# Transformer block with differential attention, decay scan and ternary-weight feed-forward

A Trainium2 kernel in raw Bass, and a series of changes to it. Each change is traced through the code, then its result is given.

The kernel works through 4096 tokens in eight blocks of 512, in two phases, with one hand-written instruction stream per engine and semaphores between the streams. In phase A TensorE transposes four x tiles per block through the PSUM tensor `ps_t`, makes twelve 128-feature projections of q, k and v in the two banks of `ps_f`, and weaves in the attention scores and mixes of earlier blocks, which use `ps_s` and `ps_o`. Beside these, a slice of the feed-forward weights is loaded into `w_in`, reduced to ternary values by ScalarE, VectorE and GPSIMD, transposed through `ps_t` and stored to DRAM by way of `w_st`. Phase B reads the attention results back and runs the output projection, the decay scan, the norms and the feed-forward layers. Each semaphore counts up over the whole run, so `at(i, per, k)` is the count that stands for step `k` of block `i`.

## The inputs

The reference program's inputs, by name, type and shape:

~~~text
x: float32 [16, 256, 512]
ctx_2048: float32 [16, 256, 512]
L0_attn_Wq: float32 [512, 512]
L0_attn_Wk: float32 [512, 512]
L0_attn_Wv: float32 [512, 512]
L0_attn_Wo: float32 [512, 512]
L0_attn_bo: float32 [512]
L0_attn_lq1: float32 [16]
L0_attn_lq2: float32 [16]
L0_attn_lk1: float32 [16]
L0_attn_lk2: float32 [16]
L0_xattn_decay: float32 [1, 16, 1]
L0_ffn_W_fc: float32 [2048, 512]
L0_ffn_W_proj: float32 [512, 2048]
~~~

## The kernel

This version passes the check below. Parts that the changes do not touch are left out, as marked.

~~~python
from contextlib import ExitStack
import concourse.bass as bass
from concourse import mybir
import numpy as np
F32 = mybir.dt.float32
F32R = mybir.dt.float32r
BF16 = mybir.dt.bfloat16
I32 = mybir.dt.int32
ALU = mybir.AluOpType
ACT = mybir.ActivationFunctionType
AX = mybir.AxisListType.X
P = 128
B, S, D = 16, 256, 512
T = B * S
SB = 512
NSB = T // SB
TT = SB // P
KC = D // P
H = 16
HD = D // H
QD = HD // 2
LANES = P // H
G = SB // LANES
HID = 2048
HC = HID // P
WGROUP = 64
FMAX = float(np.finfo(np.float32).max)
FEPS = float(np.finfo(np.float32).eps)
LN_EPS = 1e-5
LAM_INIT = 0.8 - 0.6 * float(np.exp(-0.3 * 12))
QSCALE = float(QD) ** -0.5
SCAN_SCALE = 2.0 ** -20
SCAN_CLAMP = 2.0 ** 59
SCAN_VAR_MAX = FMAX / D * SCAN_SCALE ** 2
RSQRT_MAGIC = 1597463007.0
RSQRT_STEPS = 10
def at(i, per, k):
    return i * per + k
def later(i):
    return not (isinstance(i, int) and i == 0)
def weight_rows(m, ap):
    return ap.rearrange("p (x s) -> p s x", s=2) if m < 2 else ap.rearrange("p (s x) -> p s x", s=2)
def program(nc, x_in, ctx_in, wq, wk, wv, wo, bo, lq1, lq2, lk1, lk2, decay, w_fc, w_proj, out):
# ... lines 44 to 48 left out
    q_scr = nc.dram_tensor("q_scr", [NSB, D, SB], F32, kind="Internal").ap()
    k_scr = nc.dram_tensor("k_scr", [NSB, D, SB], F32, kind="Internal").ap()
    v_scr = nc.dram_tensor("v_scr", [NSB, D, SB], F32, kind="Internal").ap()
    d_scr = nc.dram_tensor("d_scr", [P, H * G], F32, kind="Internal").ap()
    o_scr = nc.dram_tensor("o_scr", [NSB, D, SB], F32, kind="Internal").ap()
    wo_scr = nc.dram_tensor("wo_scr", [2, P, KC, D], F32, kind="Internal").ap()
    w1_scr = nc.dram_tensor("w1_scr", [P, KC, HID], F32, kind="Internal").ap()
    w2_scr = nc.dram_tensor("w2_scr", [P, HC, D], F32, kind="Internal").ap()
    with ExitStack() as stack:
        def sem(name):
            return stack.enter_context(nc.semaphore(name))
# ... lines 60 to 63 left out
        def restart():
            for r in "xyzc":
                spot[r] = region[r]
        def sb(r, name, shape, dt):
            size = int(np.prod(shape[1:])) * (2 if dt == BF16 else 4)
            where = spot[r]
            spot[r] += (size + 31) // 32 * 32
            return nc.alloc_sbuf_tensor_at(name, shape, dt, offset=where)
# ... lines 72 to 142 left out
        ps_f = stack.enter_context(nc.psum_tensor("ps_f", [P, 2, 512], F32))
        ps_s = stack.enter_context(nc.psum_tensor("ps_s", [P, 4, 512], F32))
        ps_o = stack.enter_context(nc.psum_tensor("ps_o", [P, 512], F32))
        ps_t = stack.enter_context(nc.psum_tensor("ps_t", [P, 512], F32))
# ... lines 147 to 202 left out
        O_STEPS = 2 + RSQRT_STEPS
        N_STEPS_LN = 2 + RSQRT_STEPS
        N_STEPS = 3 + RSQRT_STEPS
        M_STEPS = 1 + RSQRT_STEPS
        def weight_part(m, k, w, part):
            dst = w[:, m, k, :] if m < 3 else wo_st[:, part, k, :]
            return dst.rearrange("p (s x) -> p s x", s=2)
        def rsqrt(step, y, x, t1, t2):
            step(nc.vector.tensor_scalar(y.bitcast(I32), x.bitcast(I32), -0.5, RSQRT_MAGIC, ALU.mult, ALU.add))
            for _ in range(3):
                step(nc.vector.tensor_tensor(t1, y, y, ALU.mult))
                step(nc.vector.scalar_tensor_tensor(out=t2, in0=t1, scalar=-0.5, in1=x, op0=ALU.mult, op1=ALU.mult))
                step(nc.vector.scalar_tensor_tensor(out=y, in0=t2, scalar=1.5, in1=y, op0=ALU.add, op1=ALU.mult))
        CUTS_2 = [0, 6, 15, 24, 33, 42, 47, 52, 58, 64]
        CUTS_1 = [0, 0, 6, 12, 18, 24, 30, 36, 42, 48, 54, 59, 64]
        CUTS_M = [0, 5, 10, 16, 21, 26, 32, 37, 42, 48, 53, 58, 64]
        W_FIRST = (7, 8)
        W_SECOND = (10, 11)
        def mix_bank(c):
            return ps_s[:, 0, :] if c % 2 == 0 else ps_o[:]
        def phase_a(eng, body):
            for i in range(3):
                body(i, i >= 2, i >= 1, False)
            with eng.Fori(3, NSB) as i:
                body(i, True, True, True)
        LAG = 3
        AT_CTX = [1, 2, 3, 4]
        AT_PROJ = [4, 5, 6, 7]
        AT_SCAN = [9, 10, 11, 12]
        def phase_b(eng, body):
            body(0, True, False)
            with eng.Fori(1, NSB - 1) as i:
                body(i, True, True)
            body(NSB - 1, False, True)
        block = stack.enter_context(nc.Block())
        @block.sync
        def _(sp):
# ... lines 240 to 244 left out
            for q in range(4):
                sp.dma_start(dec[32 * q:32 * (q + 1), :], dec_v[q].to_broadcast([32, KC]),
                             allow_slow_non_contiguous=True).then_inc(dec_ld, 16)
            sp.dma_start(xa[:], x_t[0]).then_inc(xa_ld, 16)
            for part in range(2):
                sp.wait_ge(wtr_hi, 16)
                sp.wait_ge(wtr_lo, 16)
                sp.dma_start(wo_scr[part], wo_st[:, part, :, :].bitcast(F32)).then_inc(wo_wr, 16)
            def hold(*waits):
                for n, (signal, value) in enumerate(waits):
                    if n and not isinstance(value, int):
                        sp.sem_inc(passed, 1)
                    sp.wait_ge(signal, value)
            def f_written(i, chunks):
                return [(f_wr[n % 3], at(i, 64, 16 * (n // 3 + 1))) for n in chunks]
            def q_load(i, s):
                for t in range(LANES):
                    sp.dma_start(qbd[H * t:H * (t + 1), t, :, :],
                                 q_scr[i, s * 256:(s + 1) * 256, t * G:(t + 1) * G].rearrange("(a d) g -> d a g", d=QD)
                                 ).then_inc(qbd_ld, 16)
            def k2_load(i):
                for t in range(LANES):
                    sp.dma_start(k2[H * t:H * (t + 1), :, :],
                                 k_scr[i, :, t * G:(t + 1) * G].rearrange("(h d) g -> d h g", d=QD)
                                 ).then_inc(k2_ld, 16)
            def v2_load(i):
                hold(*([(av_ps, at(i, 4, 0))] if later(i) else []),
                     *f_written(i, (9, 10, 11)))
                for t in range(LANES):
                    sp.dma_start(v2[H * t:H * (t + 1), :, :],
                                 v_scr[i, :, t * G:(t + 1) * G].rearrange("(h e) g -> h e g", e=HD)
                                 ).then_inc(v2_ld, 16)
            def first_half_load(i):
                hold((s_ps, at(i, 4, 0)) if later(i) else (zeroed, 2), *f_written(i, (0, 1, 5, 6, 7)))
                q_load(i, 0)
                k2_load(i)
            def second_half_load(i):
                hold((s_ps, at(i, 4, 2)), *f_written(i, (2, 3)))
                q_load(i, 1)
            def diff_move(i):
                hold((s_diff, at(i, 2, 2)))
                sp.dma_start(d_scr, diff[:].rearrange("p h g -> p (h g)")).then_inc(d_wr, 16)
                hold((d_wr, at(i, 16, 16)))
                for t in range(LANES):
                    sp.dma_start(dbd[H * t:H * (t + 1), t, :, :],
                                 d_scr[H * t:H * (t + 1), :].rearrange("a (h g) -> h a g", g=G)
                                 ).then_inc(dbd_ld, 16)
            def o_write(i):
                hold((o_done, i + 1))
                for t in range(LANES):
                    sp.dma_start(o_scr[i, :, t * G:(t + 1) * G].rearrange("(a e) g -> a e g", e=HD),
                                 o_sb[H * t:H * (t + 1), :, :]).then_inc(o_wr, 16)
            def body(i, do_2, do_1, do_o, last=False):
                if do_2:
                    v2_load(i - 2)
                if later(i):
                    hold((wt_ps, at(i, 4, 0)))
                sp.dma_start(w_in[:].rearrange("p (r d) -> p r d", d=D), fc_t[i]).then_inc(wt_ld, 16)
                if not last:
                    hold((xt_ps, at(i, 4, 4)))
                    sp.dma_start(xa[:], x_t[i + 1]).then_inc(xa_ld, 16)
                if do_1:
                    first_half_load(i - 1)
                if do_o:
                    o_write(i - 3)
                if do_2:
                    diff_move(i - 2)
                if do_1:
                    second_half_load(i - 1)
                hold((wt_ps, at(i, 4, 2)))
                sp.dma_start(w_in[:].rearrange("p (b n) -> p b n", b=4), proj_t[i]).then_inc(wt_ld, 16)
                for r in range(2):
                    hold((wt_ev, at(i, 4, r + 1)))
                    sp.dma_start(w1_scr[:, :, bass.ds(i * 256 + r * P, P)],
                                 w_st[:, r, :].rearrange("p (k h) -> p k h", k=KC)).then_inc(wt_wr[r], 16)
                for r in range(2):
                    hold((wt_ev, at(i, 4, r + 3)))
                    sp.dma_start(w2_scr[:, bass.ds(i * 2 + r, 1), :],
                                 w_st[:, r:r + 1, :]).then_inc(wt_wr[r], 16)
            for i in range(3):
                body(i, i >= 2, i >= 1, False)
            with sp.Fori(3, NSB - 1) as i:
                body(i, True, True, True)
            body(NSB - 1, True, True, True, last=True)
            hold((f_ps, at(NSB, 12, 0)), *f_written(NSB - 1, (9, 10, 11)), *((w, at(NSB, 32, 0)) for w in wt_wr),
                 (wo_wr, 32), (o_wr, 128))
            sp.dma_start(cx[:], ctx_t[0]).then_inc(cx_ld, 16)
            sp.dma_start(ot[:], o_scr[0].rearrange("(c p) t -> p c t", p=P)).then_inc(ot_ld, 16)
            sp.dma_start(woh[:].bitcast(F32), wo_scr[0]).then_inc(wo_ld, 16)
            sp.dma_start(wol[:].bitcast(F32), wo_scr[1]).then_inc(wo_ld, 16)
            sp.dma_start(bob[:], bo.rearrange("(a n) -> a n", a=1).to_broadcast([P, D])).then_inc(bo_ld, 16)
# ... lines 336 to 340 left out
            def load_first(i):
                sp.dma_start(ot[:], o_scr[i].rearrange("(c p) t -> p c t", p=P)).then_inc(ot_ld, 16)
                sp.dma_start(cx[:], ctx_t[i]).then_inc(cx_ld, 16)
            second_half_load(NSB - 1)
            v2_load(NSB - 1)
            hold((s_ps, at(NSB, 4, 0)))
            sp.dma_start(w1[:].bitcast(F32), w1_scr).then_inc(w1_ld, 16)
            o_write(NSB - 2)
            diff_move(NSB - 1)
            hold((ot_hi, 1), (ot_lo, 1), (cx_ps, TT))
            load_first(1)
            hold((x2_done, TT))
            sp.dma_start(xb[:], x_t[1]).then_inc(xb_ld, 16)
            hold((av_ps, at(NSB, 4, 0)))
            sp.dma_start(w2[:].bitcast(F32), w2_scr).then_inc(w2_ld, 16)
            o_write(NSB - 1)
            def body_b(i, prep, fin):
# ... lines 358 to 369 left out
            body_b(NSB - 1, False, True)
            hold((o2_done, at(NSB, TT, 0)))
            sp.dma_start(out_t[NSB - 1], res[:]).then_inc(out_wr, 16)
            sp.wait_ge(out_wr, 16 * NSB)
        @block.tensor
        def _(pe):
            pe.wait_ge(id_set, 2)
            pe.wait_ge(wraw_ld, 64)
            for n in range(16):
# ... lines 379 to 381 left out
                for c in range(KC):
                    last = nc.tensor.transpose(ps_s[:, n % 4, c * P:(c + 1) * P],
                                               w_raw[:, n // 4, c, (n % 4) * P:(n % 4 + 1) * P], ident[:])
                last.then_inc(wtr_ps, 1)
            pe.wait_ge(wtr_hi, 16)
            pe.wait_ge(wtr_lo, 16)
            def x_transpose(i, t):
                if t == 0:
                    pe.wait_ge(xa_ld, at(i, 16, 16))
                    if later(i):
                        pe.wait_ge(wt_ev, at(i, 4, 0))
                else:
                    pe.wait_ge(xt_hi, at(i, TT, t))
                    pe.wait_ge(xt_lo, at(i, TT, t))
                for k in range(KC):
                    last = nc.tensor.transpose(ps_t[:, k * P:(k + 1) * P], xa[:, t, k * P:(k + 1) * P], ident[:])
                last.then_inc(xt_ps, 1)
            def project(i, n, beside):
                if n >= 2 or later(i):
                    pe.wait_ge(f_ev, at(i, 12, n - 1))
                if n == 0:
                    pe.wait_ge(xt_hi, at(i, TT, TT))
                    pe.wait_ge(xt_lo, at(i, TT, TT))
                cols = slice((n % 4) * P, (n % 4 + 1) * P)
                for k in range(KC):
                    for w, xx in ((wh, xth), (wh, xtl), (wl, xth)):
                        last = nc.tensor.matmul(ps_f[:, n % 2, :], w[:, n // 4, k, cols], xx[:, k, :],
                                                start=(k == 0 and xx is xth and w is wh),
                                                stop=(k == KC - 1 and w is wl))
                    if k == KC - 1:
                        last.then_inc(f_ps, 1)
                    beside(k)
            def scores(i, c, first, end):
                if first == 0:
                    if c % 2 == 0:
                        pe.wait_ge(qbd_ld, at(i, 256, 128 * (c // 2 + 1)))
                    if c == 0:
                        pe.wait_ge(k2_ld, at(i, 128, 128))
                    if c >= 2 or later(i):
                        pe.wait_ge(s_y, at(i, 4, c - 1))
                    if c == 2 and later(i):
                        pe.wait_ge(av_cp, at(i, 4, 0))
                        pe.wait_ge(av_sq, at(i, 4, 0))
                bank = ps_s[:, 2 * (c % 2):2 * (c % 2) + 2, :].rearrange("p b (g h) -> p (b g) h", h=2 * H)
                for g in range(first, end):
                    gg = (c % 2) * (G // 2) + g
                    last = nc.tensor.matmul(bank[:, g, :], qbd[:, :, :, gg].rearrange("p a b -> p (a b)"),
                                            k2[:, :, gg], start=True, stop=True)
                if end == G // 2:
                    last.then_inc(s_ps, 1)
            def mix(i, c, first, end):
                if first == 0:
                    if c == 0:
                        pe.wait_ge(dbd_ld, at(i, 128, 128))
                        pe.wait_ge(v2_ld, at(i, 128, 128))
                        if isinstance(i, int) and i == NSB - 2:
                            pe.wait_ge(y_done, TT)
                        if isinstance(i, int) and i == NSB - 1:
                            pe.wait_ge(xx_hi, TT)
                            pe.wait_ge(xx_lo, TT)
                        if isinstance(i, int) and i == NSB - 1:
                            pe.wait_ge(s_y, at(NSB, 4, -1))
                        else:
                            pe.wait_ge(s_y, at(i + 1, 4, 1))
                    if c >= 2 or later(i):
                        pe.wait_ge(av_cp, at(i, 4, c - 1))
                        pe.wait_ge(av_sq, at(i, 4, c - 1))
                for g in range(first, end):
                    gg = c * (G // 4) + g
                    last = nc.tensor.matmul(mix_bank(c)[:, g * HD:(g + 1) * HD],
                                            dbd[:, :, :, gg].rearrange("p a b -> p (a b)"), v2[:, :, gg],
                                            start=True, stop=True)
                if end == G // 4:
                    last.then_inc(av_ps, 1)
            def w_transpose(i, u, r):
                if u == 0 and r == 0:
                    pe.wait_ge(xt_hi, at(i, TT, TT))
                    pe.wait_ge(xt_lo, at(i, TT, TT))
                else:
                    pe.wait_ge(wt_ev, at(i, 4, 2 * u + r))
                pe.wait_ge(wt_qs, at(i, 2, u + 1))
                for k in range(4):
                    if u == 0:
                        src = w_in[:, r * D + k * P:r * D + (k + 1) * P]
                    else:
                        src = w_in[:, k * 256 + r * P:k * 256 + (r + 1) * P]
                    last = nc.tensor.transpose(ps_t[:, k * P:(k + 1) * P], src, ident[:])
                last.then_inc(wt_ps, 1)
            def woven_scores(i, half, first, end):
                for c in range(2):
                    a, b = max(first - 32 * c, 0), min(end - 32 * c, 32)
                    if a < b:
                        scores(i, 2 * half + c, a, b)
            def woven_mix(i, first, end):
                mix(i, first // 16, first % 16, (end - 1) % 16 + 1)
            def body(i, do_2, do_1, do_o):
                for t in range(TT):
                    if do_2:
                        woven_scores(i - 2, 1, CUTS_2[t], CUTS_2[t + 1])
                    x_transpose(i, t)
                if do_2:
                    woven_scores(i - 2, 1, CUTS_2[TT], CUTS_2[TT + 1])
                for n in range(12):
                    def beside(k):
                        if n == 0 and do_2:
                            woven_scores(i - 2, 1, CUTS_2[TT + 1 + k], CUTS_2[TT + 2 + k])
                        if 6 <= n <= 8 and do_1:
                            part = 4 * (n - 6) + k
                            woven_scores(i - 1, 0, CUTS_1[part], CUTS_1[part + 1])
                        if n >= 9 and do_2:
                            part = 4 * (n - 9) + k
                            woven_mix(i - 2, CUTS_M[part], CUTS_M[part + 1])
                    project(i, n, beside)
                    if n in W_FIRST:
                        w_transpose(i, 0, W_FIRST.index(n))
                    if n in W_SECOND:
                        w_transpose(i, 1, W_SECOND.index(n))
            phase_a(pe, body)
            def ctx_transpose(i, t):
                if t == 0:
                    pe.wait_ge(cx_ld, at(i, 16, 16))
                    if not later(i):
                        pe.wait_ge(wt_ev, at(NSB, 4, 0))
                    elif not (isinstance(i, int) and i == 1):
                        pe.wait_ge(m_step, at(i - 2, M_STEPS, 1))
                else:
                    pe.wait_ge(cx_sq, at(i, TT, t))
                for k in range(KC):
                    last = nc.tensor.transpose(ps_t[:, k * P:(k + 1) * P], cx[:, t, k * P:(k + 1) * P], ident[:])
                last.then_inc(cx_ps, 1)
            def out_project(i, t):
                if t == 0:
                    pe.wait_ge(ot_hi, i + 1)
                    pe.wait_ge(ot_lo, i + 1)
                    if not later(i):
                        pe.wait_ge(wo_ld, 32)
                        pe.wait_ge(av_cp, at(NSB - 2, 4, 0))
                        pe.wait_ge(av_sq, at(NSB - 2, 4, 0))
                else:
                    pe.wait_ge(y_done, at(i, TT, t))
                rows = slice(t * P, (t + 1) * P)
                for k in range(KC):
                    for a, w in ((oth, woh), (oth, wol), (otl, woh)):
                        last = nc.tensor.matmul(ps_o[:, :], a[:, k, rows], w[:, k, :],
                                                start=(k == 0 and w is woh and a is oth),
                                                stop=(k == KC - 1 and a is otl))
                last.then_inc(op_ps, 1)
            def scan_transpose(i, t):
                if t == 0:
                    pe.wait_ge(cx_sq, at(i, TT, TT))
                    pe.wait_ge(scanned, at(i, 8, 8))
                else:
                    pe.wait_ge(z_done, at(i, TT, t))
                for k in range(KC):
                    last = nc.tensor.transpose(ps_t[:, k * P:(k + 1) * P], kv[:, k, t * P:(t + 1) * P], ident[:])
                last.then_inc(rs_ps, 1)
            def x2_transpose(i, t):
                bank = (ps_t, ps_o)[t % 2]
# ... lines 540 to 547 left out
                for k in range(KC):
                    last = nc.tensor.transpose(bank[:, k * P:(k + 1) * P], x2n[:, t, k * P:(k + 1) * P], ident[:])
                last.then_inc(xx_ps, 1)
            def up(i, j):
                if j == 0:
# ... lines 553 to 556 left out
                for k in range(KC):
                    for xx in (x2h, x2l):
                        last = nc.tensor.matmul(ps_f[:, j % 2, :], w1[:, k, j * P:(j + 1) * P], xx[:, k, :],
                                                start=(k == 0 and xx is x2h), stop=(k == KC - 1 and xx is x2l))
                last.then_inc(f1_ps, 1)
            def down(i, j):
                pe.wait_ge(hh_done, at(i, HC, j + 1))
# ... lines 564 to 566 left out
                for t in range(TT):
                    for a in (hh, hl):
                        last = nc.tensor.matmul(ps_s[:, t, :], a[:, j % 4, t * P:(t + 1) * P], w2[:, j, :],
                                                start=(j == 0 and a is hh), stop=(j == HC - 1 and a is hl))
                last.then_inc(f2_ps, 1)
            def mean_square(i):
                if not later(i):
# ... lines 574 to 577 left out
                for t in range(TT):
                    last = nc.tensor.matmul(ps_t[:, t:t + 1], h_acc[:, t * P:(t + 1) * P], ones[:],
                                            start=True, stop=True)
                last.then_inc(ms_ps, 1)
            for c in (2, 3):
                scores(NSB - 2, c, 0, G // 2)
# ... lines 584 to 624 left out
        def _(act):
            act.wait_ge(lam_step, 2)
            nc.scalar.activation(lexp[:], lsum[:], ACT.Exp).then_inc(lam_exp, 1)
            for n in range(16):
                act.wait_ge(wtr_ps, n + 1)
                m, k = n // 4, n % 4
                nc.scalar.activation(weight_part(m, k, wh, 0), weight_rows(m, ps_s[:, k, :]), ACT.Copy,
                                     scale=QSCALE if m == 0 else 1.0).then_inc(wtr_hi, 1)
            def x_upper(i, t):
                act.wait_ge(xt_ps, at(i, TT, t + 1))
                if t == 0 and later(i):
                    act.wait_ge(f_ps, at(i, 12, 0))
                nc.scalar.activation(xth[:, :, t * P:(t + 1) * P], ps_t[:].rearrange("p (k t) -> p k t", k=KC),
                                     ACT.Copy).then_inc(xt_hi, 1)
            def f_copy(i, n):
                act.wait_ge(f_ps, at(i, 12, n + 1))
                if n >= 3 or later(i):
                    act.wait_ge(f_wr[n % 3], at(i, 64, 16 * (n // 3)))
                nc.scalar.activation(f_sb[:, n % 3, :], ps_f[:, n % 2, :], ACT.Copy).then_inc(f_ev, 1)
                act.wait_ge(f_ev, at(i, 12, n + 1))
                act.dma_start((q_scr, k_scr, v_scr)[n // 4][i, (n % 4) * P:(n % 4 + 1) * P, :],
                              f_sb[:, n % 3, :]).then_inc(f_wr[n % 3], 16)
            def exps(i, c):
                act.wait_ge(s_sub, at(i, 4, c + 1))
                nc.scalar.activation(sc[:, c % 2, :, :], sc[:, c % 2, :, :], ACT.Exp).then_inc(s_exp, 1)
            def mixed(i, c):
                act.wait_ge(av_ps, at(i, 4, c + 1))
                if c == 0 and later(i):
                    act.wait_ge(o_wr, at(i, 128, 0))
                nc.scalar.activation(o_sb[:, :, c * 16:(c + 1) * 16], mix_bank(c).rearrange("p (g e) -> p e g", e=HD),
                                     ACT.Copy).then_inc(av_cp, 1)
                if c >= 2:
                    act.wait_ge(o_red, at(i, 4, c - 1))
                nc.scalar.activation(o_sq[:, c % 2, :], mix_bank(c), ACT.Square).then_inc(av_sq, 1)
            def w_round(i, u):
                act.wait_ge(wt_ld, at(i, 32, 16 * (u + 1)))
                if u == 1:
                    act.wait_ge(wt_pn, at(i, 2, 1))
                elif later(i):
                    act.wait_ge(wt_pn, at(i, 2, 0))
                nc.scalar.activation(w_b[:], w_in[:], ACT.Copy).then_inc(wt_b, 1)
            def w_copy(i, u, r):
                act.wait_ge(wt_ps, at(i, 4, 2 * u + r + 1))
                if u == 1 or later(i):
                    act.wait_ge(wt_wr[r], at(i, 32, 16 * u))
                nc.scalar.activation(w_st[:, r, :], ps_t[:], ACT.Copy).then_inc(wt_ev, 1)
            def body(i, do_2, do_1, do_o):
                for t in range(TT):
                    x_upper(i, t)
                w_round(i, 0)
                if do_2:
                    exps(i - 2, 2)
                for n in range(12):
                    if do_2 and n >= 9:
                        mixed(i - 2, n - 9)
                    f_copy(i, n)
                    if do_2 and n == 2:
                        exps(i - 2, 3)
                    if n in W_FIRST:
                        w_copy(i, 0, W_FIRST.index(n))
                    if do_1 and n == 6:
                        exps(i - 1, 0)
                    if n == W_FIRST[1]:
                        w_round(i, 1)
                    if do_1 and n == 8:
                        exps(i - 1, 1)
                    if n in W_SECOND:
                        w_copy(i, 1, W_SECOND.index(n))
                if do_2:
                    mixed(i - 2, 3)
            phase_a(act, body)
            def out_upper(i):
                act.wait_ge(ot_ld, at(i, 16, 16))
                if later(i):
                    act.wait_ge(op_ps, at(i, TT, 0))
                nc.scalar.activation(oth[:], ot[:], ACT.Copy).then_inc(ot_hi, 1)
            def ctx_square(i, t):
                act.wait_ge(cx_ps, at(i, TT, t + 1))
                if t == 0 and later(i):
                    act.wait_ge(rs_ps, at(i, TT, 0))
                nc.scalar.activation(kv[:, :, t * P:(t + 1) * P], ps_t[:].rearrange("p (k t) -> p k t", k=KC),
                                     ACT.Square).then_inc(cx_sq, 1)
            def x2_upper(i, t):
                act.wait_ge(xx_ps, at(i, TT, t + 1))
                if t == 0 and later(i):
                    act.wait_ge(f1_ps, at(i, HC, 0))
                nc.scalar.activation(x2h[:, :, t * P:(t + 1) * P],
                                     (ps_t, ps_o)[t % 2][:].rearrange("p (k t) -> p k t", k=KC),
                                     ACT.Copy).then_inc(xx_hi, 1)
            def hidden(i, j):
                act.wait_ge(f1_ps, at(i, HC, j + 1))
                if j >= 1 or later(i):
                    act.wait_ge(h_done, at(i, HC, j))
                nc.scalar.activation(r_sb[:], ps_f[:, j % 2, :], ACT.Relu).then_inc(r_done, 1)
                act.wait_ge(r_done, at(i, HC, j + 1))
                if j >= 4 or later(i):
# ... lines 721 to 743 left out
            def body_b(i, prep, fin):
                for j in range(HC):
# ... lines 746 to 749 left out
                    if prep:
                        if j == 0:
                            out_upper(i + 1)
                        if j in AT_CTX:
                            ctx_square(i + 1, AT_CTX.index(j))
                    if j == 6:
                        act.wait_ge(x2_done, at(i, TT, TT))
                        if fin:
                            act.wait_ge(o1_done, at(i, TT, 0))
                        else:
                            act.wait_ge(o_wr, at(NSB, 128, 0))
                        nc.scalar.activation(x2c[:], x2n[:], ACT.Copy).then_inc(x2_cp, 1)
                if prep:
                    x2_upper(i + 1, 2)
                    x2_upper(i + 1, 3)
                act.wait_ge(f2_ps, at(i, HC, HC))
                if fin:
# ... lines 767 to 771 left out
        def _(v):
# ... lines 773 to 777 left out
            for n in range(16):
# ... lines 779 to 781 left out
                nc.vector.scalar_tensor_tensor(out=weight_part(m, k, wl, 1), in0=weight_rows(m, ps_s[:, k, :]),
                                               scalar=QSCALE if m == 0 else 1.0,
                                               in1=weight_part(m, k, wh, 0).bitcast(F32),
                                               op0=ALU.mult, op1=ALU.subtract).then_inc(wtr_lo, 1)
# ... lines 786 to 788 left out
            nc.vector.tensor_scalar(lam[:], lam[:], LAM_INIT, None, ALU.add).then_inc(lam_step, 1)
            v.wait_ge(lam_step, 4)
            def x_lower(i, t):
                v.wait_ge(xt_ps, at(i, TT, t + 1))
                v.wait_ge(xt_hi, at(i, TT, t + 1))
                cols = slice(t * P, (t + 1) * P)
                nc.vector.tensor_tensor(xtl[:, :, cols], ps_t[:].rearrange("p (k t) -> p k t", k=KC),
                                        xth[:, :, cols].bitcast(F32), ALU.subtract).then_inc(xt_lo, 1)
            def soft_first(i, c):
                y = sc[:, c % 2, :, :]
                mx = row_max[:, c % 2, :]
                bank = ps_s[:, 2 * (c % 2):2 * (c % 2) + 2, :].rearrange("p b (g h) -> p (b g) h", h=2 * H)
                v.wait_ge(s_ps, at(i, 4, c + 1))
                nc.vector.tensor_scalar(y, bank, 0.0, -FMAX, ALU.min, ALU.max).then_inc(s_neg, 1)
                v.wait_ge(s_neg, at(i, 4, c + 1))
                nc.vector.scalar_tensor_tensor(out=y, in0=bank, scalar=0.0, in1=y, op0=ALU.max,
                                               op1=ALU.add).then_inc(s_y, 1)
                v.wait_ge(s_y, at(i, 4, c + 1))
                nc.vector.tensor_reduce(out=mx, in_=y, op=ALU.max, axis=AX).then_inc(s_max, 1)
                v.wait_ge(s_max, at(i, 4, c + 1))
                nc.vector.tensor_scalar(mx, mx, FMAX, None, ALU.min).then_inc(s_cap, 1)
                v.wait_ge(s_cap, at(i, 4, c + 1))
                nc.vector.scalar_tensor_tensor(out=y, in0=y, scalar=FMAX,
                                               in1=mx.unsqueeze(2).to_broadcast([P, G // 2, 2 * H]),
                                               op0=ALU.min, op1=ALU.subtract).then_inc(s_sub, 1)
            def soft_second(i, c):
                s, gh = c // 2, c % 2
                groups = slice(gh * (G // 2), (gh + 1) * (G // 2))
                inv = row_inv[:, c % 2, :]
                v.wait_ge(s_exp, at(i, 4, c + 1))
                nc.vector.tensor_reduce(out=row_sum[:, c % 2, :], in_=sc[:, c % 2, :, :], op=ALU.add,
                                        axis=AX).then_inc(s_sum, 1)
                v.wait_ge(s_sum, at(i, 4, c + 1))
                nc.vector.reciprocal(inv, row_sum[:, c % 2, :]).then_inc(s_inv, 1)
                v.wait_ge(s_inv, at(i, 4, c + 1))
                kept = sc[:, c % 2, :, s * H:(s + 1) * H].rearrange("p g h -> p h g")
                if s == 0:
                    nc.vector.tensor_tensor(p1[:, :, groups], kept, inv.unsqueeze(1).to_broadcast([P, H, G // 2]),
                                            ALU.mult).then_inc(s_lam, 1)
                    v.wait_ge(s_lam, at(i, 4, c + 1))
                    return
                nc.vector.tensor_scalar(inv, inv, lam[:], None, ALU.mult).then_inc(s_lam, 1)
                v.wait_ge(s_lam, at(i, 4, c + 1))
                nc.vector.tensor_tensor(p2[:], kept, inv.unsqueeze(1).to_broadcast([P, H, G // 2]),
                                        ALU.mult).then_inc(s_p2, 1)
                v.wait_ge(s_p2, at(i, 2, gh + 1))
                if gh == 0 and later(i):
                    v.wait_ge(d_wr, 16 * i)
                nc.vector.tensor_tensor(diff[:, :, groups], p1[:, :, groups], p2[:],
                                        ALU.subtract).then_inc(s_diff, 1)
            def square_sum(i, c):
                v.wait_ge(av_sq, at(i, 4, c + 1))
                nc.vector.tensor_reduce(out=o_ms[:, c * 16:(c + 1) * 16],
                                        in_=o_sq[:, c % 2, :].rearrange("p (g e) -> p g e", e=HD), op=ALU.add,
                                        axis=AX).then_inc(o_red, 1)
            def rms_scale(i):
                n = [0]
                def step(ins):
                    n[0] += 1
                    ins.then_inc(o_step, 1)
                    v.wait_ge(o_step, at(i, O_STEPS, n[0]))
# ... lines 850 to 853 left out
                assert n[0] == O_STEPS
                v.wait_ge(av_cp, at(i, 4, 4))
                nc.vector.tensor_tensor(o_sb[:], o_sb[:], o_rs[:].unsqueeze(1).to_broadcast([P, HD, G]),
                                        ALU.mult).then_inc(o_done, 1)
            def w_signs(i, u):
                n = [0]
                def step(ins):
                    n[0] += 1
                    ins.then_inc(wt_step, 1)
                    v.wait_ge(wt_step, at(i, 8, 4 * u + n[0]))
                wb = w_b[:].rearrange("p (q w) -> p q w", w=WGROUP)
                thr = gthr[:].unsqueeze(2).to_broadcast([P, 2 * D // WGROUP, WGROUP])
                v.wait_ge(wt_b, at(i, 2, u + 1))
                if u == 1:
                    v.wait_ge(wt_qs, at(i, 2, 1))
                elif later(i):
                    v.wait_ge(wt_qs, at(i, 2, 0))
                step(nc.vector.tensor_reduce(out=gsum[:], in_=wb, op=ALU.add, axis=AX, apply_absolute_value=True))
                step(nc.vector.tensor_scalar(gscale[:], gsum[:], 1.0 / WGROUP, 1e-8, ALU.mult, ALU.max))
                step(nc.vector.tensor_scalar(gthr[:], gscale[:], 257.0 / 512.0, None, ALU.mult))
                step(nc.vector.tensor_tensor(w_pos[:].rearrange("p (q w) -> p q w", w=WGROUP), wb, thr, ALU.is_gt))
                nc.vector.scalar_tensor_tensor(out=w_neg[:].rearrange("p (q w) -> p q w", w=WGROUP), in0=wb,
                                               scalar=-1.0, in1=thr, op0=ALU.mult, op1=ALU.is_gt).then_inc(wt_pn, 1)
            def body(i, do_2, do_1, do_o):
                for t in range(TT):
                    x_lower(i, t)
                if do_2:
                    soft_first(i - 2, 2)
                if do_o:
                    rms_scale(i - 3)
                if do_2:
                    soft_first(i - 2, 3)
                    soft_second(i - 2, 2)
                    soft_second(i - 2, 3)
                w_signs(i, 0)
                if do_1:
                    soft_first(i - 1, 0)
                    soft_second(i - 1, 0)
                    soft_first(i - 1, 1)
                w_signs(i, 1)
                if do_1:
                    soft_second(i - 1, 1)
                if do_2:
                    for c in range(4):
                        square_sum(i - 2, c)
            phase_a(v, body)
            def out_lower(i):
                v.wait_ge(ot_ld, at(i, 16, 16))
                v.wait_ge(ot_hi, i + 1)
                if later(i):
                    v.wait_ge(op_ps, at(i, TT, 0))
                nc.vector.tensor_tensor(otl[:], ot[:], oth[:].bitcast(F32), ALU.subtract).then_inc(ot_lo, 1)
            def add_projection(i, t):
                v.wait_ge(op_ps, at(i, TT, t + 1))
                v.wait_ge(xb_bias, at(i, TT, t + 1))
                nc.vector.tensor_tensor(xb[:, t, :], ps_o[:], xb[:, t, :], ALU.add).then_inc(y_done, 1)
                v.wait_ge(y_done, at(i, TT, t + 1))
                nc.vector.bn_stats(stats[:, t, :], xb[:, t, :]).then_inc(y_st, 1)
            def norm(i, sem_, per, first, ready, src, dst, done, eps=LN_EPS, scale=None, var_max=None):
                n = [first]
                def step(ins):
                    n[0] += 1
                    ins.then_inc(sem_, 1)
                    v.wait_ge(sem_, at(i, per, n[0]))
# ... lines 918 to 951 left out
            def x2_norm(i):
                if later(i):
                    v.wait_ge(x2_cp, i)
                norm(i, n_step, 2 * N_STEPS, N_STEPS, z_st, xb, x2n, x2_done, eps=LN_EPS * SCAN_SCALE ** 2,
                     var_max=SCAN_VAR_MAX)
            def x2_lower(i, t):
                v.wait_ge(xx_ps, at(i, TT, t + 1))
                v.wait_ge(xx_hi, at(i, TT, t + 1))
                cols = slice(t * P, (t + 1) * P)
                nc.vector.tensor_tensor(x2l[:, :, cols], (ps_t, ps_o)[t % 2][:].rearrange("p (k t) -> p k t", k=KC),
                                        x2h[:, :, cols].bitcast(F32), ALU.subtract).then_inc(xx_lo, 1)
            def hidden_lower(i, j):
                v.wait_ge(hh_done, at(i, HC, j + 1))
                v.wait_ge(h_done, at(i, HC, j + 1))
                if j >= 4 or later(i):
                    v.wait_ge(f2_ps, at(i, HC, j - 3))
                nc.vector.tensor_tensor(hl[:, j % 4, :], h_sb[:, j % 4, :], hh[:, j % 4, :].bitcast(F32),
                                        ALU.subtract).then_inc(hl_done, 1)
            def hidden_rms(i):
                n = [0]
                def step(ins):
                    n[0] += 1
                    ins.then_inc(m_step, 1)
                    v.wait_ge(m_step, at(i, M_STEPS, n[0]))
# ... lines 976 to 987 left out
            def out_norm(i):
                norm(i, m2_step, N_STEPS_LN, 0, o1_st, res, res, o2_done)
            def x1_norm(i):
                norm(i, n_step, 2 * N_STEPS, 0, y_st, xb, xb, x1_done, scale=SCAN_SCALE)
# ... lines 992 to 1055 left out
        def _(pool):
            nc.gpsimd.memset(ident[:], 0.0).then_inc(id_set, 1)
            pool.wait_ge(id_set, 1)
            nc.gpsimd.affine_select(out=ident[:], in_=ident[:], compare_op=ALU.not_equal, fill=1.0, base=0,
# ... lines 1060 to 1064 left out
            nc.gpsimd.memset(dbd[:], 0.0).then_inc(zeroed, 1)
            def body(i, do_2, do_1, do_o):
                for u in range(2):
                    pool.wait_ge(wt_pn, at(i, 2, u + 1))
                    pool.wait_ge(wt_step, at(i, 8, 4 * (u + 1)))
                    nc.gpsimd.tensor_tensor(w_pos[:], w_pos[:], w_neg[:], ALU.subtract).then_inc(wt_q, 1)
                    pool.wait_ge(wt_q, at(i, 2, u + 1))
                    nc.gpsimd.tensor_tensor(w_in[:].rearrange("p (q w) -> p q w", w=WGROUP),
                                            w_pos[:].rearrange("p (q w) -> p q w", w=WGROUP),
                                            gscale[:].unsqueeze(2).to_broadcast([P, 2 * D // WGROUP, WGROUP]),
                                            ALU.mult).then_inc(wt_qs, 1)
            phase_a(pool, body)
            def add_bias(i, t):
                if t == 0:
                    pool.wait_ge(xb_ld, at(i, 16, 16))
                nc.gpsimd.tensor_tensor(xb[:, t, :], xb[:, t, :], bob[:], ALU.add).then_inc(xb_bias, 1)
# ... lines 1081 to 1101 left out
INPUTS = ["x", "ctx_2048", "L0_attn_Wq", "L0_attn_Wk", "L0_attn_Wv", "L0_attn_Wo", "L0_attn_bo", "L0_attn_lq1",
          "L0_attn_lq2", "L0_attn_lk1", "L0_attn_lk2", "L0_xattn_decay", "L0_ffn_W_fc", "L0_ffn_W_proj"]
def kernel(**inputs):
# ... lines 1105 to 1108 left out
    for name in INPUTS:
        a = np.ascontiguousarray(inputs[name])
        arrays[f"in_{name}"] = a
        args.append(nc.dram_tensor(f"in_{name}", a.shape, mybir.dt.from_np(a.dtype), kind="ExternalInput").ap())
    out = nc.dram_tensor("out_y", (B, S, D), F32, kind="ExternalOutput").ap()
# ... lines 1114 to 1117 left out
~~~

## The check

Each version is built for the chip and then run in the instruction-level simulator with its race detector on. The run must end, and the outputs must be finite and agree with the reference within bounds. A version can fail by a data race (a PSUM bank conflict among them), a semaphore race, a deadlock, NaN or inf, wrong values, a read of memory that it has not written, or a refusal by the build. The simulator fills memory that was never written with NaN and refuses most reads of bytes that still belong to an earlier tile.

## Change 1, to the kernel above

~~~diff
--- before.py
+++ after.py
@@ -217,7 +217,7 @@
         CUTS_1 = [0, 0, 6, 12, 18, 24, 30, 36, 42, 48, 54, 59, 64]
         CUTS_M = [0, 5, 10, 16, 21, 26, 32, 37, 42, 48, 53, 58, 64]
         W_FIRST = (7, 8)
-        W_SECOND = (10, 11)
+        W_SECOND = (1, 2)
         def mix_bank(c):
             return ps_s[:, 0, :] if c % 2 == 0 else ps_o[:]
         def phase_a(eng, body):
@@ -294,17 +294,25 @@
                 for t in range(LANES):
                     sp.dma_start(o_scr[i, :, t * G:(t + 1) * G].rearrange("(a e) g -> a e g", e=HD),
                                  o_sb[H * t:H * (t + 1), :, :]).then_inc(o_wr, 16)
+            def w2_write(i):
+                for r in range(2):
+                    hold((wt_ev, at(i, 4, r + 3)))
+                    sp.dma_start(w2_scr[:, bass.ds(i * 2 + r, 1), :],
+                                 w_st[:, r:r + 1, :]).then_inc(wt_wr[r], 16)
             def body(i, do_2, do_1, do_o, last=False):
                 if do_2:
                     v2_load(i - 2)
-                if later(i):
-                    hold((wt_ps, at(i, 4, 0)))
-                sp.dma_start(w_in[:].rearrange("p (r d) -> p r d", d=D), fc_t[i]).then_inc(wt_ld, 16)
+                if not later(i):
+                    sp.dma_start(w_in[:].rearrange("p (r d) -> p r d", d=D), fc_t[i]).then_inc(wt_ld, 16)
                 if not last:
                     hold((xt_ps, at(i, 4, 4)))
                     sp.dma_start(xa[:], x_t[i + 1]).then_inc(xa_ld, 16)
                 if do_1:
                     first_half_load(i - 1)
+                if later(i):
+                    hold((wt_ps, at(i, 4, 0)))
+                    sp.dma_start(w_in[:].rearrange("p (r d) -> p r d", d=D), fc_t[i]).then_inc(wt_ld, 16)
+                    w2_write(i - 1)
                 if do_o:
                     o_write(i - 3)
                 if do_2:
@@ -317,15 +325,12 @@
                     hold((wt_ev, at(i, 4, r + 1)))
                     sp.dma_start(w1_scr[:, :, bass.ds(i * 256 + r * P, P)],
                                  w_st[:, r, :].rearrange("p (k h) -> p k h", k=KC)).then_inc(wt_wr[r], 16)
-                for r in range(2):
-                    hold((wt_ev, at(i, 4, r + 3)))
-                    sp.dma_start(w2_scr[:, bass.ds(i * 2 + r, 1), :],
-                                 w_st[:, r:r + 1, :]).then_inc(wt_wr[r], 16)
             for i in range(3):
                 body(i, i >= 2, i >= 1, False)
             with sp.Fori(3, NSB - 1) as i:
                 body(i, True, True, True)
             body(NSB - 1, True, True, True, last=True)
+            w2_write(NSB - 1)
             hold((f_ps, at(NSB, 12, 0)), *f_written(NSB - 1, (9, 10, 11)), *((w, at(NSB, 32, 0)) for w in wt_wr),
                  (wo_wr, 32), (o_wr, 128))
             sp.dma_start(cx[:], ctx_t[0]).then_inc(cx_ld, 16)
@@ -389,7 +394,7 @@
                 if t == 0:
                     pe.wait_ge(xa_ld, at(i, 16, 16))
                     if later(i):
-                        pe.wait_ge(wt_ev, at(i, 4, 0))
+                        pe.wait_ge(wt_ev, at(i - 1, 4, 2))
                 else:
                     pe.wait_ge(xt_hi, at(i, TT, t))
                     pe.wait_ge(xt_lo, at(i, TT, t))
@@ -454,11 +459,11 @@
                 if end == G // 4:
                     last.then_inc(av_ps, 1)
             def w_transpose(i, u, r):
-                if u == 0 and r == 0:
-                    pe.wait_ge(xt_hi, at(i, TT, TT))
-                    pe.wait_ge(xt_lo, at(i, TT, TT))
-                else:
-                    pe.wait_ge(wt_ev, at(i, 4, 2 * u + r))
+                pe.wait_ge(wt_ev, at(i, 4, 2 * u + r))
+                if r == 0:
+                    tiles = TT if u == 0 or isinstance(i, int) and i == NSB - 1 else 2 * TT
+                    pe.wait_ge(xt_hi, at(i, TT, tiles))
+                    pe.wait_ge(xt_lo, at(i, TT, tiles))
                 pe.wait_ge(wt_qs, at(i, 2, u + 1))
                 for k in range(4):
                     if u == 0:
@@ -494,9 +499,11 @@
                     project(i, n, beside)
                     if n in W_FIRST:
                         w_transpose(i, 0, W_FIRST.index(n))
-                    if n in W_SECOND:
-                        w_transpose(i, 1, W_SECOND.index(n))
+                    if n in W_SECOND and later(i):
+                        w_transpose(i - 1, 1, W_SECOND.index(n))
             phase_a(pe, body)
+            for r in range(2):
+                w_transpose(NSB - 1, 1, r)
             def ctx_transpose(i, t):
                 if t == 0:
                     pe.wait_ge(cx_ld, at(i, 16, 16))
@@ -671,7 +678,6 @@
             def body(i, do_2, do_1, do_o):
                 for t in range(TT):
                     x_upper(i, t)
-                w_round(i, 0)
                 if do_2:
                     exps(i - 2, 2)
                 for n in range(12):
@@ -684,15 +690,19 @@
                         w_copy(i, 0, W_FIRST.index(n))
                     if do_1 and n == 6:
                         exps(i - 1, 0)
-                    if n == W_FIRST[1]:
+                    if n == 4:
+                        w_round(i, 0)
+                    if n == 10:
                         w_round(i, 1)
                     if do_1 and n == 8:
                         exps(i - 1, 1)
-                    if n in W_SECOND:
-                        w_copy(i, 1, W_SECOND.index(n))
+                    if n in W_SECOND and later(i):
+                        w_copy(i - 1, 1, W_SECOND.index(n))
                 if do_2:
                     mixed(i - 2, 3)
             phase_a(act, body)
+            for r in range(2):
+                w_copy(NSB - 1, 1, r)
             def out_upper(i):
                 act.wait_ge(ot_ld, at(i, 16, 16))
                 if later(i):
@@ -890,12 +900,12 @@
                     soft_first(i - 1, 0)
                     soft_second(i - 1, 0)
                     soft_first(i - 1, 1)
-                w_signs(i, 1)
-                if do_1:
                     soft_second(i - 1, 1)
-                if do_2:
-                    for c in range(4):
+                for c in range(4):
+                    if do_2:
                         square_sum(i - 2, c)
+                    if c == 1:
+                        w_signs(i, 1)
             phase_a(v, body)
             def out_lower(i):
                 v.wait_ge(ot_ld, at(i, 16, 16))
~~~

The second-half weight transposes and copies move into the next block at `n` 1 and 2, with the `w_in` loads, `w2_scr` writes, `w_round` and `w_signs` re-placed to suit. Two things are to be checked: whether `ps_t` is drained at every handover between `x_transpose` and `w_transpose`, and whether the new order of holds on the sync queue lets every engine's awaited loads be issued.

In block i both engines now handle the pair (i-1, 1) at `n` 1 and 2 and the pair (i, 0) at `n` 7 and 8, so copy (i, u, r) still brings `wt_ev` to 4i+2u+r+1. `x_transpose(i, 0)` awaits 4i-2, the copy of (i-1, 0, 1), last reader of `ps_t`. `w_transpose(i - 1, 1, 0)` awaits `xt_hi` and `xt_lo` at 4(i-1)+8 = 4i+4, all tiles of block i; for block 7 `tiles` is `TT`, giving 32, the total. `w_transpose(i, 0, 0)` awaits `wt_ev` 4i, the copy of (i-1, 1, 1). Every handover is drained.

Of the counts that TensorE raises in block i, sync holds for `xt_ps` 4i+4, `s_ps` 4i-4, `wt_ps` 4i, `s_ps` 4i-2 and `wt_ps` 4i+2. TensorE raises these at the tiles, `n` 0, 2, 8 and 8, in that order. Its other holds on the engines are met by earlier blocks, by ScalarE's copies at `n` 1, 2, 7 and 8, or by VectorE's `rms_scale(i - 3)` and `soft_second(i - 2, 3)`, both ahead of `w_signs(i, 0)`. From block 1 on the `fc_t` load follows `n` 2 and `w_round(i, 0)` wants it at `n` 4; the `proj_t` load follows `n` 8 and is wanted at `n` 10. `w_signs(i, 1)` follows `square_sum` 0 and 1, the ones `mixed` chunks 2 and 3 await. No load waits on its own consumer.

Verdict: it passes the check.

Result: the version passed the check.

## Change 2, on top of change 1

~~~diff
--- before.py
+++ after.py
@@ -213,13 +213,15 @@
                 step(nc.vector.tensor_tensor(t1, y, y, ALU.mult))
                 step(nc.vector.scalar_tensor_tensor(out=t2, in0=t1, scalar=-0.5, in1=x, op0=ALU.mult, op1=ALU.mult))
                 step(nc.vector.scalar_tensor_tensor(out=y, in0=t2, scalar=1.5, in1=y, op0=ALU.add, op1=ALU.mult))
-        CUTS_2 = [0, 6, 15, 24, 33, 42, 47, 52, 58, 64]
-        CUTS_1 = [0, 0, 6, 12, 18, 24, 30, 36, 42, 48, 54, 59, 64]
+        CUTS_2 = [0, 5, 10, 15, 20, 29, 33, 37, 42, 46, 51, 55, 60, 64]
+        CUTS_1 = [0, 0, 0, 7, 13, 20, 26, 33, 39, 46, 52, 58, 64]
         CUTS_M = [0, 5, 10, 16, 21, 26, 32, 37, 42, 48, 53, 58, 64]
         W_FIRST = (7, 8)
         W_SECOND = (1, 2)
         def mix_bank(c):
             return ps_s[:, 0, :] if c % 2 == 0 else ps_o[:]
+        def x_bank(t):
+            return ps_t[:] if t % 2 == 0 else ps_f[:, 0, :]
         def phase_a(eng, body):
             for i in range(3):
                 body(i, i >= 2, i >= 1, False)
@@ -395,11 +397,14 @@
                     pe.wait_ge(xa_ld, at(i, 16, 16))
                     if later(i):
                         pe.wait_ge(wt_ev, at(i - 1, 4, 2))
+                elif t == 1:
+                    if later(i):
+                        pe.wait_ge(f_ev, at(i - 1, 12, 11))
                 else:
-                    pe.wait_ge(xt_hi, at(i, TT, t))
-                    pe.wait_ge(xt_lo, at(i, TT, t))
+                    pe.wait_ge(xt_hi, at(i, TT, t - 1))
+                    pe.wait_ge(xt_lo, at(i, TT, t - 1))
                 for k in range(KC):
-                    last = nc.tensor.transpose(ps_t[:, k * P:(k + 1) * P], xa[:, t, k * P:(k + 1) * P], ident[:])
+                    last = nc.tensor.transpose(x_bank(t)[:, k * P:(k + 1) * P], xa[:, t, k * P:(k + 1) * P], ident[:])
                 last.then_inc(xt_ps, 1)
             def project(i, n, beside):
                 if n >= 2 or later(i):
@@ -425,8 +430,8 @@
                     if c >= 2 or later(i):
                         pe.wait_ge(s_y, at(i, 4, c - 1))
                     if c == 2 and later(i):
-                        pe.wait_ge(av_cp, at(i, 4, 0))
-                        pe.wait_ge(av_sq, at(i, 4, 0))
+                        pe.wait_ge(av_cp, at(i - 1, 4, 3))
+                        pe.wait_ge(av_sq, at(i - 1, 4, 3))
                 bank = ps_s[:, 2 * (c % 2):2 * (c % 2) + 2, :].rearrange("p b (g h) -> p (b g) h", h=2 * H)
                 for g in range(first, end):
                     gg = (c % 2) * (G // 2) + g
@@ -488,8 +493,9 @@
                     woven_scores(i - 2, 1, CUTS_2[TT], CUTS_2[TT + 1])
                 for n in range(12):
                     def beside(k):
-                        if n == 0 and do_2:
-                            woven_scores(i - 2, 1, CUTS_2[TT + 1 + k], CUTS_2[TT + 2 + k])
+                        if n <= 1 and do_2:
+                            part = TT + 1 + 4 * n + k
+                            woven_scores(i - 2, 1, CUTS_2[part], CUTS_2[part + 1])
                         if 6 <= n <= 8 and do_1:
                             part = 4 * (n - 6) + k
                             woven_scores(i - 1, 0, CUTS_1[part], CUTS_1[part + 1])
@@ -641,7 +647,7 @@
                 act.wait_ge(xt_ps, at(i, TT, t + 1))
                 if t == 0 and later(i):
                     act.wait_ge(f_ps, at(i, 12, 0))
-                nc.scalar.activation(xth[:, :, t * P:(t + 1) * P], ps_t[:].rearrange("p (k t) -> p k t", k=KC),
+                nc.scalar.activation(xth[:, :, t * P:(t + 1) * P], x_bank(t).rearrange("p (k t) -> p k t", k=KC),
                                      ACT.Copy).then_inc(xt_hi, 1)
             def f_copy(i, n):
                 act.wait_ge(f_ps, at(i, 12, n + 1))
@@ -802,7 +808,7 @@
                 v.wait_ge(xt_ps, at(i, TT, t + 1))
                 v.wait_ge(xt_hi, at(i, TT, t + 1))
                 cols = slice(t * P, (t + 1) * P)
-                nc.vector.tensor_tensor(xtl[:, :, cols], ps_t[:].rearrange("p (k t) -> p k t", k=KC),
+                nc.vector.tensor_tensor(xtl[:, :, cols], x_bank(t).rearrange("p (k t) -> p k t", k=KC),
                                         xth[:, :, cols].bitcast(F32), ALU.subtract).then_inc(xt_lo, 1)
             def soft_first(i, c):
                 y = sc[:, c % 2, :, :]
~~~

Odd x tiles are transposed into `ps_f[:, 0, :]` instead of `ps_t`, score cuts spread over two projections, and `scores` waits for one mix chunk fewer. Two things are to be checked: whether `ps_f[:, 0, :]` is free at `x_transpose` tile 1 and drained before `project` reuses it, and whether `av_cp` and `av_sq` at `at(i - 1, 4, 3)` cover every read of the `ps_s` banks being rewritten.

`project(i - 1, 10)` is the previous block's last writer of `ps_f[:, 0, :]`, and its reader `f_copy(i - 1, 10)` brings `f_ev` to 12(i-1)+11, exactly what tile 1 awaits. `project(i - 1, 11)` uses bank 1. Tile 2 awaits `xt_hi` and `xt_lo` 4i+1, so tile 0 has left `ps_t`; tile 3 awaits 4i+2, so tile 1 has left `ps_f`. `project(i, 0)` awaits 4i+4 on both. Readers and writer all use `x_bank(t)`, so bank 0 is free when taken and drained when returned.

`scores(i, 2)` writes `ps_s` banks 0 and 1. `mix_bank` puts even chunks in bank 0 and odd ones in `ps_o`. Count 4(i-1)+3 on `av_cp` and `av_sq` covers both reads of chunk 2, and chunk 3 lies in `ps_o`. `s_y` 4i+1 covers the bank reads of `soft_first(i, 0)`; its later steps work in `y`.

`part` runs from 5 to 12, so the cuts reach `CUTS_2[13]`, 64. Chunk 2 ends in `n` 0 and chunk 3 in `n` 1, before `exps(i - 2, 3)` is awaited at `n` 2. `CUTS_1` still ends chunk 0 in part 6 and chunk 1 in part 11.

Verdict: it passes the check.

Result: the version passed the check.

## Change 3, on top of change 1

~~~diff
--- before.py
+++ after.py
@@ -213,8 +213,8 @@
                 step(nc.vector.tensor_tensor(t1, y, y, ALU.mult))
                 step(nc.vector.scalar_tensor_tensor(out=t2, in0=t1, scalar=-0.5, in1=x, op0=ALU.mult, op1=ALU.mult))
                 step(nc.vector.scalar_tensor_tensor(out=y, in0=t2, scalar=1.5, in1=y, op0=ALU.add, op1=ALU.mult))
-        CUTS_2 = [0, 6, 15, 24, 33, 42, 47, 52, 58, 64]
-        CUTS_1 = [0, 0, 6, 12, 18, 24, 30, 36, 42, 48, 54, 59, 64]
+        CUTS_2 = [0, 5, 10, 15, 20, 29, 33, 37, 42, 46, 51, 55, 60, 64]
+        CUTS_1 = [0, 0, 0, 7, 13, 20, 26, 33, 39, 46, 52, 58, 64]
         CUTS_M = [0, 5, 10, 16, 21, 26, 32, 37, 42, 48, 53, 58, 64]
         W_FIRST = (7, 8)
         W_SECOND = (1, 2)
~~~

The tables `CUTS_2` and `CUTS_1` get new cut points, `CUTS_2` with four more entries, while the code that indexes them stays. Two things are to be checked: whether the `woven_scores` calls through `CUTS_1` finish each chunk in time for the `exps` that waits on it, and whether those through `CUTS_2` cover all 64 groups, so that `s_ps` is raised for every chunk.

With 32 groups to a chunk, `CUTS_1` ends chunk 0 in part 6, groups 26 to 33, at `n` 7, `k` 2, and chunk 1 in part 11, at `n` 8, `k` 3. ScalarE awaits `exps(i - 1, 0)` after `f_copy(i, 6)`, and `project(i, 7)` needs only `f_ev` 12i+6, given by `f_copy(i, 5)`. Chunk 1 likewise ends before `exps(i - 1, 1)` is needed. These cuts are in time.

`CUTS_2` is read around the tiles up to index 5 and, under `if n == 0 and do_2:`, up to `CUTS_2[TT + 2 + k]`, index 9. That entry is now 46. Chunk 3 stops after 14 of its 32 groups, `end == G // 2` is never true, and `s_ps` is not raised for it.

Block 2 is first with `do_2`. `s_ps` reaches 3, and VectorE stops in `soft_first(0, 3)` at 4. ScalarE, past `f_copy(2, 2)` with `f_ev` 27, stops in `exps(0, 3)` for `s_sub` 4. TensorE runs `project(2, 4)` on 27 and stops in `project(2, 5)` at 28, ahead of the next scores at `n` 6. The circle is closed.

Verdict: it deadlocks.

Result: the version deadlocked.

~~~text
DeadlockException: Deadlock detected!
simulate(): machine quiescent with 53 timeline(s) still parked — deadlock:
  core 0 I-1541: parked on DeviceAcquire { device: Engine { engine: PE, component: WAIT_STAGE }, role: OTHER, parts: DeviceParts { mask: 65535, mode: 0 } }
  core 0 I-1541: parked on SemWait { wait: SyncWait { sync_type: semaphore, id: 117, ant_name: Some("f_ev"), wait_mode: sem_ge_imm, wait_value: Some(28), wait_reg: None }, receive_overhead_ns: 29 }
  core 0 I-1542: parked on DeviceAcquire { device: Engine { engine: PE, component: WAIT_STAGE }, role: OTHER, parts: DeviceParts { mask: 65535, mode: 0 } }
  core 0 I-1543: parked on DeviceAcquire { device: Engine { engine: PE, component: WAIT_STAGE }, role: OTHER, parts: DeviceParts { mask: 65535, mode: 0 } }
[cut]
~~~

## Change 4, on top of change 2

~~~diff
--- before.py
+++ after.py
@@ -327,12 +327,15 @@
                     hold((wt_ev, at(i, 4, r + 1)))
                     sp.dma_start(w1_scr[:, :, bass.ds(i * 256 + r * P, P)],
                                  w_st[:, r, :].rearrange("p (k h) -> p k h", k=KC)).then_inc(wt_wr[r], 16)
+                for r in range(2):
+                    hold((wt_ev, at(i, 4, r + 3)))
+                    sp.dma_start(w2_scr[:, bass.ds(i * 2 + r, 1), :],
+                                 w_st[:, r:r + 1, :]).then_inc(wt_wr[r], 16)
             for i in range(3):
                 body(i, i >= 2, i >= 1, False)
             with sp.Fori(3, NSB - 1) as i:
                 body(i, True, True, True)
             body(NSB - 1, True, True, True, last=True)
-            w2_write(NSB - 1)
             hold((f_ps, at(NSB, 12, 0)), *f_written(NSB - 1, (9, 10, 11)), *((w, at(NSB, 32, 0)) for w in wt_wr),
                  (wo_wr, 32), (o_wr, 128))
             sp.dma_start(cx[:], ctx_t[0]).then_inc(cx_ld, 16)
~~~

The sync body gains `w2_scr` writes for block `i` at its end, keeps `w2_write(i - 1)`, and loses the closing `w2_write(NSB - 1)`. Two things are to be checked: whether the hold on `wt_ev` at `r + 3` can be met before the sync queue issues the next block's loads, and whether each `wt_wr` count that `w_copy` awaits means that all reads of that `w_st` row are finished.

`wt_ev` 4i+3 comes from `w_copy(i, 1, 0)`, in ScalarE's block i+1 at `n` 1. That needs `xa` for block i+1, `proj_t[i]` and the `w1_scr` write, all issued earlier in sync's block i. Count 4i+4 comes at `n` 2, after `exps(i - 1, 3)`, whose queries `second_half_load(i - 1)` also fetched in block i. The hold is met.

`w_copy` allows two transfers per `w_st` row and block: it awaits `wt_wr[r]` 32i+16, then 32(i+1). Sync now issues three, since `w2_write(i)` in block i+1 repeats the new write. For row 0 of block 0 they end at 16, 32 and 48. The repeat stores to the same row of `w2_scr` after a hold on `wt_ev` 3, which through `w_copy(0, 1, 0)` implies `wt_wr[0]` 16, not 32. One queue does not order two DMA writes of the same bytes without a wait on a completion semaphore (the Trainium skill, "DMA: Bandwidth & Descriptors"), so the two writes race.

Later, at `n` 7, `w_copy(1, 0, 0)` passes on 32 while the repeat may still read row 0. The double store alone carries equal bytes; this overwrite could corrupt `w2_scr` on a chip.

Verdict: it fails with a data race.

Result: the version failed with a data race.

~~~text
RaceCondition: Single-core race (core 0)
WRITE(w2_scr) without proper synchronization with prior op WRITE(w2_scr) that updates wt_wr0 to 32, but this WRITE only waited on wt_wr0 >= 16. Both are SDMA packets (numbered per (queue, engine) ring, over the whole run, in the order their producers registered them): prior is packets on HWDGE queue of SP (qSPDynamicHW) engines 0,1,2,3,4,5,6,7,8,9,10,11,12,13,14,15 (#20 on engine 0); current is packets on HWDGE queue of SP (qSPDynamicHW) engines 0,1,2,3,4,5,6,7,8,9,10,11,12,13,14,15 (#40 on engine 0): same ring (engine 0), but no packet from #20 up to (not including) #40 carries DMB or WB, and [cut]
[cut]
~~~
